# A change to a kernel

A Trainium2 kernel in raw Bass. Each change is traced through the code before it is run; then its result is given, and at the end why.

## The inputs

From the reference program:

~~~python
kernel_name = 'mk_macaron_d2_jaxref_r8_b773a1'
~~~

The reference program's inputs, by name, type and shape:

~~~text
L0_attn_x: float32 [8, 512, 256]
L0_attn_Wq: float32 [256, 256]
L0_attn_bq: float32 [256]
L0_attn_Wk: float32 [256, 256]
L0_attn_bk: float32 [256]
L0_attn_Wv: float32 [256, 256]
L0_attn_bv: float32 [256]
L0_attn_Wo: float32 [256, 256]
L0_attn_bo: float32 [256]
L0_ffn_gate_w: float32 [16, 256]
L0_ffn_sgate_w: float32 [1, 256]
L0_ffn_w13: float32 [16, 352, 256]
L0_ffn_w2: float32 [16, 256, 176]
L0_ffn_shared_gate_up_w: float32 [1408, 256]
L0_ffn_shared_down_w: float32 [256, 704]
L1_attn_S_n: float32 [2, 256]
L1_attn_W_Q: float32 [256, 256]
L1_attn_hh_b: float32 [256]
L1_attn_gn_weight: float32 [256]
L1_attn_gn_bias: float32 [256]
L1_ffn_W: float32 [256, 256]
L1_ffn_b: float32 [256]
L1_ffn_lora_A: float32 [8, 16, 256]
L1_ffn_lora_B: float32 [8, 256, 16]
L1_ffn_gate_w: float32 [8, 256]
L1_ffn_gate_b: float32 [8]
~~~

## The kernel

This version passes the check below. Parts that the changes do not touch are left out, as marked.

~~~python
from contextlib import ExitStack
import concourse.bass as bass
import numpy as np
from concourse import mybir
# ... lines 5 to 10 stand in the diff
P = 128
B, T, E = 8, 512, 256
TILES = T // P
KT = E // P
NE, TOPK = 16, 4
# ... lines 16 to 21 stand in the diff
ROWS = STACK + 3
LE, LK, R = 8, 2, 16
LR = LE * R
LCOLS = E + LR + LE
RD = 64
G, GC = 32, 8
# ... lines 28 to 30 left out
class Chain:
    def __init__(self, eng, sem, per, need):
        self.eng, self.sem, self.per, self.need = eng, sem, per, need
    def start(self, it):
        self.it, self.n = it, 0
    def step(self, ins, stand=None):
        self.n += 1
        ins.then_inc(self.sem, 1)
# ... lines 39 to 45 stand in the diff
        def sem(name):
            return ctx.enter_context(nc.semaphore(name))
        X = sb("X", [P, B * TILES, E])
        w13 = sb("w13", [P, KT, UNITS * 2 * I])
        w2 = sb("w2", [P, 2, UNITS * E])
# ... lines 51 to 60 left out
        bgate = sb("bgate", [P, LE])
        bmix = sb("bmix", [P, E])
        gnw = sb("gnw", [P, E])
        gnb = sb("gnb", [P, E])
        ident = sb("ident", [P, P])
# ... lines 66 to 72 stand in the diff
        mhalf = sb("mhalf", [P, G * TILES])
        stats = sb("stats", [P, TILES, 6])
        mv = sb("mv", [P, B * TILES, 2])
        mvb = sb("mvb", [P, TILES, 2])
        veps = sb("veps", [P, TILES])
# ... lines 78 to 89 stand in the diff
            if dt != F32:
                ap = ap.bitcast(dt)
            if len(shape) == 3:
                ap = ap.rearrange("p (a b) -> p a b", b=shape[2])
            if len(shape) == 4:
# ... lines 95 to 105 stand in the diff
        counted = []
        def sems(ph, names):
            made = {n: sem(f"{ph}_{n}") for n in names.split()}
# ... lines 109 to 118 stand in the diff
            eng.wait_ge(sem, n + 1)
        def stand(eng, sem, n):
            need(eng, sem, n)
            eng.sem_inc(s_stood, 1)
        def each_batch(eng):
            return eng.Fori(0, B)
        def ln_vector(v, s, b, with_stats=True):
            if with_stats:
                for j in range(TILES):
                    v.bn_stats(stats[:, j, :], X[:, b * TILES + j, :]).then_inc(s["stats"], 1)
                stand(v, s["stats"], (b + 1) * TILES)
                for j in range(TILES):
                    v.bn_aggr(mvb[:, j, :], stats[:, j, :]).then_inc(s["aggr"], 1)
                need(v, s["aggr"], (b + 1) * TILES)
                v.tensor_copy(mv[:, bass.ds(b * TILES, TILES), :], mvb[:, :, :]).then_inc(s["mv"], 1)
                need(v, s["rstd"], b + 1)
            need(v, s["xt"], b)
            for j in range(TILES):
                t = b * TILES + j
                v.tensor_scalar(xn[:, j, :], X[:, t, :], mv[:, t, 0:1], rstd[:, bass.ds(t, 1)],
                                ALU.subtract, ALU.mult).then_inc(s["xn"], 1)
        def ln_gpsimd(g, s, b):
# ... lines 141 to 143 left out
            g.tensor_tensor(rstd[:, bass.ds(b * TILES, TILES)], veps[:, :], mhalf[:, 0:TILES], ALU.pow).then_inc(s["rstd"], 1)
        def ln_tensor(t, s, b):
            need(t, s["xn"], (b + 1) * TILES)
            need(t, s["xnT"], b * KT)
            for k in range(KT):
                for j in range(TILES):
                    m = t.transpose(bank[k][:, j * P:(j + 1) * P], xn[:, j, k * P:(k + 1) * P], ident[:, :])
            m.then_inc(s["xt"], 1)
        def ln_scalar(a, s, b, natural=False):
            need(a, s["xt"], b + 1)
            need(a, s["prev"], b)
            for k in range(KT):
                if natural:
                    dst = xnT[:, k, :].rearrange("p (h t o) -> p h o t", h=2, o=2)
                    src = bank[k][:, :].rearrange("p (h o t) -> p h o t", h=2, o=2)
                else:
                    dst, src = xnT[:, k, :], bank[k][:, :]
                a.activation(dst, src, ACT.Copy).then_inc(s["xnT"], 1)
        used[0] = 0
        lg = part([P, TILES, NE + 1])
        lgs = part([P, TILES, NE])
        top8 = part([P, TILES, 8])
# ... lines 166 to 177 stand in the diff
                ln_tensor(t, s, b)
                need(t, s["xnT"], (b + 1) * KT)
                need(t, s["lg"], b)
                for j in range(TILES):
                    for k in range(KT):
# ... lines 183 to 199 stand in the diff
                need(v, s["prev"], b + 1)
                v.tensor_copy(lg[:, :, :], psL).then_inc(s["lg"], 1)
                stand(v, s["lg"], b + 1)
                for j in range(TILES):
                    ins = v.max(top8[:, j, :], lg[:, j, 0:NE])
                ch.step(ins, stand)
                for j in range(TILES):
# ... lines 207 to 307 stand in the diff
        qk = part([P, 2 * H, D])
        rc = part([P, 2 * H, D])
        rs = part([P, 2 * H, D])
        V = part([P, TILES, H, D + 1])
# ... lines 312 to 532 left out
        used[0] = 0
# ... lines 534 to 543 left out
        gT = part([LR, T])
        def lora_tensor(t, s):
            with each_batch(t) as b:
                ln_tensor(t, s, b)
                need(t, s["xnT"], (b + 1) * KT)
                need(t, s["x"], b * TILES)
                for j in range(TILES):
                    for k in range(KT):
                        m = t.matmul(bank[2 + j][:, 0:LCOLS], xnT[:, k, j * P:(j + 1) * P], wl[:, k, :],
                                     start=(k == 0), stop=(k == KT - 1))
                    m.then_inc(s["up"], 1)
                need(t, s["gated"], b + 1)
                for j in range(TILES):
                    m = t.transpose(bank[6][:, j * P:(j + 1) * P], gxa[:, j, :], ident[:, :])
                m.then_inc(s["tr"], 1)
                need(t, s["gT"], b + 1)
                for j in range(TILES):
                    m = t.matmul(bank[2 + j][:, 0:E], gT[:, j * P:(j + 1) * P], wlb[:, :], start=False, stop=True,
                                 skip_group_check=True)
                    m.then_inc(s["lora"], 1)
        def lora_scalar(a, s):
            with each_batch(a) as b:
                need(a, s["xt"], b + 1)
                need(a, s["up"], b * TILES)
                for k in range(KT):
                    a.activation(xnT[:, k, :], bank[k][:, :], ACT.Copy).then_inc(s["xnT"], 1)
                need(a, s["lg"], b + 1)
                a.activation(lex[:, :, :], ldiff[:, :, :], ACT.Exp).then_inc(s["ex"], 1)
                need(a, s["tr"], b + 1)
                a.activation(gT[:, :], bank[6][:, :], ACT.Copy).then_inc(s["gT"], 1)
        def lora_gpsimd(g, s):
            with each_batch(g) as b:
                ln_gpsimd(g, s, b)
        def lora_vector(v, s):
            ch = Chain(v, s["chain"], 11, need)
            with each_batch(v) as b:
# ... lines 580 to 582 left out
                for j in range(TILES):
                    ins = v.tensor_tensor(llg[:, j, :], bank[2 + j][:, E + LR:LCOLS], bgate[:, :], ALU.add)
                ch.step(ins, stand)
                for j in range(TILES):
                    ins = v.max(ltop[:, j, :], llg[:, j, :])
                ch.step(ins)
                v.tensor_tensor(ldiff[:, :, :], ltop[:, :, 1:2], ltop[:, :, 0:1], ALU.subtract).then_inc(s["lg"], 1)
                for j in range(TILES):
                    ins = v.max_index(lidx[:, j, :], ltop[:, j, :], llg[:, j, :])
                ch.step(ins)
# ... lines 593 to 599 stand in the diff
                ch.step(v.tensor_tensor(lgw[:, :, 1:2], lex[:, :, :], lgw[:, :, 0:1], ALU.mult))
                ch.step(v.tensor_tensor(loh[:, :, :, :], loh[:, :, :, :],
                                        lgw[:, :, :].unsqueeze(3).to_broadcast([P, TILES, LK, LE]), ALU.mult))
                ch.step(v.tensor_reduce(lgm[:, :, :], loh[:, :, :, :].rearrange("p j k e -> p j e k"), AX_X, ALU.add))
                for j in range(TILES):
                    ins = v.tensor_tensor(gxa[:, j, :].rearrange("p (e r) -> p e r", r=R),
                                          bank[2 + j][:, E:E + LR].rearrange("p (e r) -> p e r", r=R),
                                          lgm[:, j, :].unsqueeze(2).to_broadcast([P, LE, R]), ALU.mult)
                ins.then_inc(s["gated"], 1)
                for j in range(TILES):
                    ins = v.tensor_tensor(X[:, b * TILES + j, :], X[:, b * TILES + j, :], blh[:, :], ALU.add)
                ch.step(ins)
                for j in range(TILES):
                    t = b * TILES + j
                    need(v, s["lora"], t + 1)
                    v.scalar_tensor_tensor(out=X[:, t, :], in0=bank[2 + j][:, 0:E], scalar=0.5, in1=X[:, t, :],
                                           op0=ALU.mult, op1=ALU.add).then_inc(s["x"], 1)
                ch.end()
        used[0] = 0
# ... lines 619 to 656 left out
        def mix_vector(v):
            s = mi
            ch = Chain(v, s["chain"], 14, need)
            with each_batch(v) as b:
# ... lines 661 to 682 left out
                wide = [P, TILES * G, GC]
# ... lines 684 to 694 left out
                for c in range(KT):
                    for hf in range(2):
                        x = X[:, b * TILES + 2 * c + hf, :]
                        src = bank[6 + c][:, hf * E:(hf + 1) * E].rearrange("p (o t) -> p t o", o=2)
                        ins = v.tensor_tensor(x.rearrange("p (t o) -> p t o", o=2), x.rearrange("p (t o) -> p t o", o=2), src,
                                              ALU.add)
                    ins.then_inc(s["x"], 1)
                need(v, s["x"], (b + 1) * KT)
                ch.end()
# ... lines 704 to 727 stand in the diff
                sp.dma_start(o[b], X[:, bass.ds(b * TILES, TILES), :].rearrange("p (h o) e -> p h (o e)", o=2)).then_inc(s_out, 16)
# ... lines 729 to 734 stand in the diff
                g.dma_start(dst, d[name]).then_inc(s_w["const"], 16)
            g.dma_start(rope_a[:, :, :, :], d["rope_a"].rearrange("p (n s c) -> p n s c", n=TILES, s=2)).then_inc(s_w["const"], 16)
            g.dma_start(rope_m[:, :, :, :], d["rope_m"].rearrange("p (n s c) -> p n s c", n=TILES, s=2)).then_inc(s_w["const"], 16)
            for dst, name in BIASES:
                n = d[name].shape[0]
                g.dma_start(dst, d[name].rearrange("(a n) -> a n", a=1).to_broadcast([P, n])).then_inc(s_w["const"], 16)
            for dst, name in WEIGHTS:
                g.dma_start(dst[:, :, :], d[name].rearrange("(k p) n -> p k n", p=P)).then_inc(s_w["const"], 16)
# ... lines 743 to 803 stand in the diff
            v.wait_ge(s_w["x"], 16 * B)
            def close(ph, sem_x, n):
                need(v, sem_x, n)
# ... lines 807 to 816 stand in the diff
                elif ph == "mx":
# ... lines 818 to 832 stand in the diff
        cos = np.repeat(np.cos(ang), 2, -1)
        sin = np.stack([-np.sin(ang), np.sin(ang)], -1).reshape(cos.shape)
        return np.stack([cos, sin], -2).astype(np.float32)
    p, n = np.arange(P)[:, None], np.arange(TILES)[None, :]
# ... lines 837 to 839 left out
def kernel(**inputs):
# ... lines 841 to 861 left out
    host.update(tables())
    nc = _bacc.Bacc("TRN2", target_bir_lowering=False, num_devices=1)
    arrays, d = {}, {}
    for name, v in host.items():
# ... lines 866 to 871 stand in the diff
~~~

## The check

Each version is built for the chip and then run in the instruction-level simulator with its race detector on. The run must end, and the outputs must be finite and agree with the reference within bounds. A version can fail by a data race, a semaphore race, a deadlock, NaN or inf, wrong values, a read of memory that it has not written, or a refusal by the build. The simulator fills memory that was never written with NaN and refuses most reads of bytes that still belong to an earlier tile. The race detector takes semaphore waits and drains, with what follows from them, as order. Queue order serves between TensorE's matmuls and transposes, except in the row-tile case below; on another engine it does not order a compute instruction's write after an earlier compute instruction's read, whatever the distance. It also counts as data races, when nothing orders them, two engines on one PSUM bank and 32-partition quadrant, reads included; two matmuls from different row tiles of one tiling mode into one bank and quadrant; and two Pool instructions in which different Q7 cores both read or both write the same 16 partitions, the cores being counted from each operand's start partition. A wait on an engine's compute instruction covers its earlier compute instructions. Most reads of SBUF or PSUM bytes last written under another tensor's name are refused, padding included.

## Change 1, to the kernel above

~~~diff
--- before.py
+++ after.py
@@ -5,6 +5,7 @@
 F32 = mybir.dt.float32
 BF16 = mybir.dt.bfloat16
 U32 = mybir.dt.uint32
+I32 = mybir.dt.int32
 ALU = mybir.AluOpType
 ACT = mybir.ActivationFunctionType
 AX_X = mybir.AxisListType.X
@@ -16,6 +17,7 @@
 I = 176
 SH = 704 // I
 UNITS = NE + SH
+SLOT_TILES = B * T * TOPK // P + NE
 HK = I // 2
 H, D = 16, 16
 STACK = 6 * D
@@ -39,7 +41,7 @@
         (stand or self.need)(self.eng, self.sem, self.it * self.per + self.n)
     def end(self):
         assert self.n == self.per, self.n
-def build(nc, d, out):
+def build(nc, d, XS, YS, out):
     with ExitStack() as ctx:
         def sb(name, shape, dt=F32):
             return ctx.enter_context(nc.sbuf_tensor(name, shape, dt))[(slice(None),) * len(shape)]
@@ -66,7 +68,10 @@
         identb = sb("identb", [P, P], BF16)
         mask_qk = sb("mask_qk", [P, P], BF16)
         mask_kq = sb("mask_kq", [P, P], BF16)
-        iota16 = sb("iota16", [P, NE])
+        iota = sb("iota", [P, SLOT_TILES])
+        tri = sb("tri", [P, P], BF16)
+        ones = sb("ones", [P, P], BF16)
+        zeros = sb("zeros", [P, E])
         rope_a = sb("rope_a", [P, TILES, 2, D])
         rope_m = sb("rope_m", [P, TILES, 2, RD])
         epsc = sb("epsc", [P, G * TILES])
@@ -78,12 +83,11 @@
         rstd = sb("rstd", [P, B * TILES])
         xn = sb("xn", [P, TILES, E])
         xnT = sb("xnT", [P, KT, T])
-        ffn_coef = sb("ffn_coef", [P, B * TILES, UNITS])
         work = sb("work", [P, WORK])
         used = [0]
         def part(shape, dt=F32):
             n = int(np.prod(shape[1:]))
-            words = n if dt in (F32, U32) else (n + 1) // 2
+            words = n if dt in (F32, U32, I32) else (n + 1) // 2
             ap = work[0:shape[0], used[0]:used[0] + words]
             used[0] += words
             assert used[0] <= WORK, used[0]
@@ -95,11 +99,13 @@
                 ap = ap.rearrange("p (a b c) -> p a b c", b=shape[2], c=shape[3])
             return ap
         bank = [ctx.enter_context(nc.psum_tensor(f"bank{i}", [P, 512], F32))[:, :] for i in range(8)]
-        s_w = {n: sem(f"s_{n}") for n in ("x", "const", "ffn")}
+        s_w = {n: sem(f"s_{n}") for n in ("x", "const", "ffn", "slots")}
         s_init = sem("s_init")
         s_out = sem("s_out")
         s_pool = sem("s_pool")
         s_go = sem("s_go")
+        s_zero = sem("s_zero")
+        s_again = sem("s_again")
         s_stood = sem("s_stood")
         PHASES = ("f0", "at", "f1", "l0", "mx", "l1")
         done = {p: sem(f"done_{p}") for p in PHASES}
@@ -109,10 +115,12 @@
             counted.extend(made.values())
             return made
         PREP = "stats aggr mv veps rstd xn xt xnT prev"
-        ro = {p: sems(p + "r", PREP + " logits lg chain ex") for p in ("f0", "f1")}
-        un = {p: sems(p + "u", "xn xt xnT up act hid tr hT down acc") for p in ("f0", "f1")}
+        mo = sems("mo", PREP + " logits lg chain ex member count ichain ready sxn sfree scat gidx gat0 gat1 comb cchain "
+                  "u_xn u_xt u_xnT u_up u_act u_hid u_tr u_hT u_down u_acc "
+                  "ld0 ld1 ld2 ld3 r_tx r_xT r_up r_act r_hid r_tr r_hT r_down r_ys st0 st1 st2 st3")
+        software = (mo["scat"], mo["gat0"], mo["gat1"])
         at = sems("at", PREP + " qk v qkb vb rot_c chain split tr qkT s mx m3 m3T m3s maxrow st pexp pv osb on onT oT wo tmp x")
-        lo = {p: sems(p, PREP + " up lg chain ex gated tr gT lora x") for p in ("l0", "l1")}
+        lo = sems("lo", PREP + " up lg chain ex gated tr gT lora x")
         mi = sems("mx", PREP + " up chain th ve rs tr x")
         block = ctx.enter_context(nc.Block())
         def need(eng, sem, n):
@@ -166,12 +174,38 @@
         idx8 = part([P, TILES, 8], U32)
         idxf = part([P, TILES, 8])
         ex = part([P, TILES, NE + 1])
+        exk = part([P, TILES, TOPK])
         den = part([P, TILES])
         rden = part([P, TILES])
         onehot = part([P, TILES, TOPK, NE])
+        chosen = part([P, B * TILES * TOPK, NE], BF16)
+        chosen4 = chosen.rearrange("p (t k) e -> p t k e", k=TOPK)
+        member = part([P, B * TILES, NE], BF16)
+        wk = part([P, B * TILES, TOPK])
+        wsh = part([P, B * TILES])
+        slot = part([P, B * TILES * TOPK], U32)
+        slots16 = part([P, 2, TILES * TOPK], U32)
+        tile_e = part([P, SLOT_TILES], I32)
+        ntile = part([P, 2, NE])
+        ntile_i = part([P, NE], I32)
         sg = part([P, 2, I])
         hid = part([P, 2, I])
         hT = part([HK, 2, 2 * P])
+        xT = part([P, 2, 2 * P])
+        region_a = used[0]
+        big = part([P, SLOT_TILES * NE])
+        region_a_end = used[0]
+        used[0] = region_a
+        xs = part([P, 4, E])
+        ys = part([P, 4, E])
+        used[0] = region_a_end
+        region_b = used[0]
+        tot = part([P, 2, B * TILES, NE])
+        pos = part([P, B * TILES, NE])
+        used[0] = region_b
+        xsc = part([P, 2, TILES, E])
+        used[0] = region_b
+        got = part([P, 2, TOPK, E])
         psL = bank[2][:, 0:TILES * 32].rearrange("p (j c) -> p j c", c=32)[:, :, 0:NE + 1]
         def router_tensor(t, s):
             with each_batch(t) as b:
@@ -183,17 +217,22 @@
                         m = t.matmul(bank[2][:, j * 32:j * 32 + NE + 1], xnT[:, k, j * P:(j + 1) * P],
                                      gates_w[:, k, :], start=(k == 0), stop=(k == KT - 1))
                 m.then_inc(s["prev"], 1)
+            need(t, s["member"], 1)
+            members = member.rearrange("p t e -> p (t e)")
+            t.matmul(bank[3][:, :], tri[:, :], members, start=True, stop=True)
+            t.matmul(bank[4][:, :], ones[:, :], members, start=True, stop=True).then_inc(s["count"], 1)
         def router_scalar(a, s):
             with each_batch(a) as b:
                 ln_scalar(a, s, b)
                 need(a, s["logits"], b + 1)
-                a.activation(ex[:, :, 0:NE], lgs[:, :, :], ACT.Exp).then_inc(s["ex"], 1)
+                a.activation(ex[:, :, 0:NE], lgs[:, :, :], ACT.Exp)
+                a.activation(exk[:, :, :], idxf[:, :, 0:TOPK], ACT.Exp)
                 a.activation(ex[:, :, NE:NE + 1], lg[:, :, NE:NE + 1], ACT.Exp, scale=-1.0).then_inc(s["ex"], 1)
         def router_gpsimd(g, s):
             with each_batch(g) as b:
                 ln_gpsimd(g, s, b)
         def router_vector(v, s):
-            ch = Chain(v, s["chain"], 12, need)
+            ch = Chain(v, s["chain"], 10, need)
             with each_batch(v) as b:
                 ch.start(b)
                 ln_vector(v, s, b)
@@ -207,101 +246,315 @@
                     ins = v.max_index(idx8[:, j, :], top8[:, j, :], lg[:, j, 0:NE])
                 ch.step(ins)
                 ch.step(v.tensor_copy(idxf[:, :, :], idx8[:, :, :]))
+                ch.step(v.tensor_tensor(
+                    chosen4[:, bass.ds(b * TILES, TILES), :, :],
+                    idxf[:, :, 0:TOPK].unsqueeze(3).to_broadcast([P, TILES, TOPK, NE]),
+                    iota[:, 0:NE].unsqueeze(1).unsqueeze(1).to_broadcast([P, TILES, TOPK, NE]), ALU.is_equal))
+                v.tensor_reduce(member[:, bass.ds(b * TILES, TILES), :],
+                                chosen4[:, bass.ds(b * TILES, TILES), :, :].rearrange("p j k e -> p j e k"), AX_X, ALU.max)
                 v.tensor_tensor(lgs[:, :, :], lg[:, :, 0:NE], top8[:, :, 0:1].to_broadcast([P, TILES, NE]),
+                                ALU.subtract)
+                v.tensor_tensor(idxf[:, :, 0:TOPK], top8[:, :, 0:TOPK], top8[:, :, 0:1].to_broadcast([P, TILES, TOPK]),
                                 ALU.subtract).then_inc(s["logits"], 1)
-                ch.step(v.tensor_tensor(
-                    onehot[:, :, :, :], idxf[:, :, 0:TOPK].unsqueeze(3).to_broadcast([P, TILES, TOPK, NE]),
-                    iota16[:, :].unsqueeze(1).unsqueeze(1).to_broadcast([P, TILES, TOPK, NE]), ALU.is_equal))
-                need(v, s["ex"], 2 * b + 2)
+                need(v, s["ex"], b + 1)
                 ch.step(v.tensor_reduce(den[:, :], ex[:, :, 0:NE], AX_X, ALU.add))
                 ch.step(v.reciprocal(rden[:, :], den[:, :]))
                 ch.step(v.tensor_scalar(rden[:, :], rden[:, :], 0.5, None, ALU.mult))
-                ch.step(v.tensor_tensor(lgs[:, :, :], ex[:, :, 0:NE],
-                                        rden[:, :].unsqueeze(2).to_broadcast([P, TILES, NE]), ALU.mult))
-                ch.step(v.tensor_tensor(onehot[:, :, :, :], onehot[:, :, :, :],
-                                        lgs[:, :, :].unsqueeze(2).to_broadcast([P, TILES, TOPK, NE]), ALU.mult))
-                v.tensor_reduce(ffn_coef[:, bass.ds(b * TILES, TILES), 0:NE],
-                                onehot[:, :, :, :].rearrange("p j k e -> p j e k"), AX_X, ALU.add)
+                v.tensor_tensor(wk[:, bass.ds(b * TILES, TILES), :], exk[:, :, :],
+                                rden[:, :].unsqueeze(2).to_broadcast([P, TILES, TOPK]), ALU.mult)
                 ch.step(v.tensor_scalar(den[:, :], ex[:, :, NE], 2.0, 2.0, ALU.mult, ALU.add))
                 ch.step(v.reciprocal(rden[:, :], den[:, :]))
-                ch.step(v.tensor_copy(ffn_coef[:, bass.ds(b * TILES, TILES), NE:UNITS],
-                                      rden[:, :].unsqueeze(2).to_broadcast([P, TILES, SH])))
+                ch.step(v.tensor_copy(wsh[:, bass.ds(b * TILES, TILES)], rden[:, :]))
                 ch.end()
+            v.tensor_copy(den[:, :], rden[:, :]).then_inc(s["member"], 1)
+            c = Chain(v, s["ichain"], 24, need)
+            c.start(0)
+            need(v, s["count"], 1)
+            c.step(v.tensor_copy(tot[:, 0].rearrange("p t e -> p (t e)"), bank[4][:, :]))
+            src, n = 0, 1
+            while n < B * TILES:
+                v.tensor_copy(tot[:, 1 - src, 0:n, :], tot[:, src, 0:n, :])
+                c.step(v.tensor_tensor(tot[:, 1 - src, n:, :], tot[:, src, n:, :], tot[:, src, 0:B * TILES - n, :], ALU.add))
+                src, n = 1 - src, 2 * n
+            flat = tot[:, 1 - src].rearrange("p t e -> p (t e)")
+            c.step(v.tensor_tensor(flat, tot[:, src].rearrange("p t e -> p (t e)"), bank[4][:, :], ALU.subtract))
+            c.step(v.tensor_tensor(pos.rearrange("p t e -> p (t e)"), flat, bank[3][:, :], ALU.add))
+            c.step(v.tensor_scalar(ntile_i[:, :], tot[:, src, B * TILES - 1, :], 1.0 / P,
+                                   (P - 1.0) / P - 0.5 + 0.5 / P, ALU.mult, ALU.add))
+            c.step(v.tensor_copy(ntile[:, 0, :], ntile_i[:, :]))
+            e_src, n = 0, 1
+            while n < NE:
+                v.tensor_copy(ntile[:, 1 - e_src, 0:n], ntile[:, e_src, 0:n])
+                c.step(v.tensor_tensor(ntile[:, 1 - e_src, n:], ntile[:, e_src, n:], ntile[:, e_src, 0:NE - n], ALU.add))
+                e_src, n = 1 - e_src, 2 * n
+            ends = ntile[:, e_src, :]
+            starts = ntile[:, 1 - e_src, :]
+            c.step(v.tensor_copy(starts, ntile_i[:, :]))
+            c.step(v.tensor_tensor(starts, ends, starts, ALU.subtract))
+            c.step(v.tensor_scalar(starts, starts, float(P), None, ALU.mult))
+            c.step(v.tensor_tensor(pos[:, :, :], pos[:, :, :], starts.unsqueeze(1).to_broadcast([P, B * TILES, NE]), ALU.add))
+            picked = big[:, 0:B * TILES * TOPK * NE].rearrange("p (t k e) -> p t k e", k=TOPK, e=NE)
+            c.step(v.tensor_tensor(picked, chosen4[:, :, :, :], pos[:, :, :].unsqueeze(2).to_broadcast([P, B * TILES, TOPK, NE]),
+                                   ALU.mult))
+            slotf = tot[:, 0].rearrange("p t e -> p (t e)")[:, 0:B * TILES * TOPK]
+            c.step(v.tensor_reduce(slotf, big[:, 0:B * TILES * TOPK * NE].rearrange("p (a e) -> p a e", e=NE), AX_X, ALU.add))
+            c.step(v.tensor_copy(slot[:, :], slotf))
+            table = big[0:1, :].rearrange("p (i e) -> p i e", e=NE)
+            wide = [1, SLOT_TILES, NE]
+            c.step(v.tensor_tensor(table, iota[0:1, :].unsqueeze(2).to_broadcast(wide), ends[0:1].unsqueeze(1).to_broadcast(wide),
+                                   ALU.is_ge))
+            tef = pos.rearrange("p t e -> p (t e)")[0:1, 0:SLOT_TILES]
+            c.step(v.tensor_reduce(tef, table, AX_X, ALU.add))
+            c.step(v.tensor_scalar(tile_e[0:1, :], tef, float(NE - 1), None, ALU.min))
+            c.end()
+            v.tensor_copy(den[:, :], rden[:, :]).then_inc(s["ready"], 1)
         AHEAD = 2
-        def unit_up(t, s, u, j, e):
-            need(t, s["hid"], u + 1)
+        NU = SH * TILES
+        HALF = B // 2
+        def shared_tensor(t, s, b):
+            need(t, s["u_xn"], (b + 1) * TILES)
+            need(t, s["u_xnT"], b * KT)
             for k in range(KT):
-                m = t.matmul(bank[2 + j % 2][:, 0:2 * I], xnT[:, k, j * P:(j + 1) * P],
-                             w13[:, k, bass.ds(e * (2 * I), 2 * I)], start=(k == 0), stop=(k == KT - 1))
-            m.then_inc(s["up"], 1)
-        def unit_tr(t, s, u, j):
-            need(t, s["hid"], u + 1 + AHEAD)
-            need(t, s["hT"], u + 1)
-            for c in range(2):
-                m = t.transpose(bank[4 + j % 2][0:HK, c * P:(c + 1) * P], hid[:, j % 2, c * HK:(c + 1) * HK],
-                                ident[:, :])
-            m.then_inc(s["tr"], 1)
-        def unit_down(t, s, u, j, e):
-            need(t, s["hT"], u + 1 + AHEAD)
-            need(t, s["acc"], u + 1)
-            for c in range(2):
-                m = t.matmul(bank[6 + j % 2][:, 0:E], hT[:, j % 2, c * P:(c + 1) * P],
-                             w2[0:HK, c, bass.ds(e * E, E)], start=(c == 0), stop=(c == 1))
-            m.then_inc(s["down"], 1)
-        def units_tensor(t, s):
-            with each_batch(t) as b:
-                ln_tensor(t, s, b)
-                stand(t, s["xnT"], (b + 1) * KT)
-                with t.Fori(0, UNITS) as e:
-                    u = (b * UNITS + e) * TILES
-                    for j in range(TILES + 2):
-                        if j < TILES:
-                            unit_up(t, s, u + j, j, e)
-                        if 1 <= j <= TILES:
-                            unit_tr(t, s, u + j - 1, j - 1)
-                        if j >= 2:
-                            unit_down(t, s, u + j - 2, j - 2, e)
-        def units_scalar(a, s):
-            a.sem_inc(s["hT"], AHEAD)
-            with each_batch(a) as b:
-                need(a, s["xt"], b + 1)
-                need(a, s["up"], b * UNITS * TILES)
+                for j in range(TILES):
+                    m = t.transpose(bank[k][:, j * P:(j + 1) * P], xn[:, j, k * P:(k + 1) * P], ident[:, :])
+            m.then_inc(s["u_xt"], 1)
+            need(t, s["u_xnT"], (b + 1) * KT)
+            for q in range(NU + 2):
+                if q < NU:
+                    e, j = NE + q // TILES, q % TILES
+                    need(t, s["u_hid"], b * NU + q + 1)
+                    for k in range(KT):
+                        m = t.matmul(bank[2 + q % 2][:, 0:2 * I], xnT[:, k, j * P:(j + 1) * P],
+                                     w13[:, k, e * 2 * I:(e + 1) * 2 * I], start=(k == 0), stop=(k == KT - 1))
+                    m.then_inc(s["u_up"], 1)
+                if 1 <= q <= NU:
+                    i = q - 1
+                    need(t, s["u_hid"], b * NU + i + 1 + AHEAD)
+                    need(t, s["u_hT"], b * NU + i + 1)
+                    for c in range(2):
+                        m = t.transpose(bank[4 + i % 2][0:HK, c * P:(c + 1) * P], hid[:, i % 2, c * HK:(c + 1) * HK], ident[:, :])
+                    m.then_inc(s["u_tr"], 1)
+                if q >= 2:
+                    i = q - 2
+                    e = NE + i // TILES
+                    need(t, s["u_hT"], b * NU + i + 1 + AHEAD)
+                    need(t, s["u_acc"], b * NU + i + 1)
+                    for c in range(2):
+                        m = t.matmul(bank[6 + i % 2][:, 0:E], hT[:, i % 2, c * P:(c + 1) * P], w2[0:HK, c, e * E:(e + 1) * E],
+                                     start=(c == 0), stop=(c == 1))
+                    m.then_inc(s["u_down"], 1)
+        def shared_scalar(a, s, b):
+            need(a, s["u_xt"], b + 1)
+            need(a, s["u_up"], b * NU)
+            for k in range(KT):
+                a.activation(xnT[:, k, :], bank[k][:, :], ACT.Copy).then_inc(s["u_xnT"], 1)
+            for q in range(NU + 1):
+                if q < NU:
+                    need(a, s["u_up"], b * NU + q + 1)
+                    need(a, s["u_hid"], b * NU + q + 1)
+                    a.activation(sg[:, q % 2, :], bank[2 + q % 2][:, 0:I], ACT.Silu).then_inc(s["u_act"], 1)
+                if q >= 1:
+                    i = q - 1
+                    need(a, s["u_tr"], b * NU + i + 1 + AHEAD)
+                    need(a, s["u_down"], b * NU + i + 1)
+                    a.activation(hT[:, i % 2, :], bank[4 + i % 2][0:HK, 0:2 * P], ACT.Copy).then_inc(s["u_hT"], 1)
+        def shared_vector(v, s, b, between):
+            need(v, s["u_xt"], b)
+            for j in range(TILES):
+                t = b * TILES + j
+                v.tensor_scalar(xn[:, j, :], X[:, t, :], mv[:, t, 0:1], rstd[:, bass.ds(t, 1)],
+                                ALU.subtract, ALU.mult).then_inc(s["u_xn"], 1)
+            for q in range(NU + 2):
+                if q < NU:
+                    need(v, s["u_act"], b * NU + q + 1)
+                    need(v, s["u_tr"], b * NU + q + 1)
+                    v.scalar_tensor_tensor(out=hid[:, q % 2, :], in0=sg[:, q % 2, :], scalar=wsh[:, bass.ds(b * TILES + q % TILES, 1)],
+                                           in1=bank[2 + q % 2][:, I:2 * I], op0=ALU.mult, op1=ALU.mult).then_inc(s["u_hid"], 1)
+                if q >= 2:
+                    i = q - 2
+                    t = b * TILES + i % TILES
+                    need(v, s["u_down"], b * NU + i + 1 + AHEAD)
+                    v.tensor_tensor(X[:, t, :], X[:, t, :], bank[6 + i % 2][:, 0:E], ALU.add).then_inc(s["u_acc"], 1)
+                    between(i)
+        def scatter_vector(v, s, b, h):
+            need(v, s["sfree"], b + 1)
+            v.tensor_copy(slots16[:, h, :], slot[:, bass.ds(b * TILES * TOPK, TILES * TOPK)])
+            for j in range(TILES):
+                t = b * TILES + j
+                ins = v.tensor_scalar(xsc[:, h, j, :], X[:, t, :], mv[:, t, 0:1], rstd[:, bass.ds(t, 1)], ALU.subtract, ALU.mult)
+            ins.then_inc(s["sxn"], 1)
+        def scatter_gpsimd(g, s, b, h):
+            need(g, s["sxn"], b + 1)
+            g.sem_inc(s_stood, 1)
+            for j in range(TILES):
+                for k in range(TOPK):
+                    c = j * TOPK + k
+                    g.indirect_dma_start(XS[:, :], bass.IndirectOffsetOnAxis(slots16[:, h, c:c + 1], 0),
+                                         xsc[:, h, j, :], None).then_inc(s["scat"], 16)
+            g.wait_ge(s["scat"], (b + 1) * TILES * TOPK * 16)
+            g.sem_inc(s["sfree"], 1)
+        def gather_gpsimd(g, s, tile, q):
+            need(g, s["comb"], tile + 1)
+            g.sem_inc(s_stood, 1)
+            for k in range(TOPK):
+                c = (q % (2 * TILES)) * TOPK + k
+                idx = slots16.rearrange("p a c -> p (a c)")[:, c:c + 1]
+                g.indirect_dma_start(got[:, q % 2, k, :], None, YS[:, :], bass.IndirectOffsetOnAxis(idx, 0)).then_inc(s[f"gat{q % 2}"], 16)
+        def combine_vector(v, s, ch, i, q):
+            tile = i * 2 * TILES + q
+            v.wait_ge(s[f"gat{q % 2}"], (i * TILES + q // 2 + 1) * TOPK * 16)
+            for k in range(TOPK):
+                ins = v.scalar_tensor_tensor(out=X[:, tile, :], in0=got[:, q % 2, k, :], scalar=wk[:, tile, k:k + 1],
+                                             in1=X[:, tile, :], op0=ALU.mult, op1=ALU.add)
+                if k < TOPK - 1:
+                    ch.step(ins)
+            ins.then_inc(s["comb"], 1)
+        UNROLL = 4
+        def routed(eng, step):
+            for r in range(UNROLL):
+                step(0, r, lambda lag, r=r: 0 <= r - lag)
+            with eng.Fori(1, SLOT_TILES // UNROLL - 1) as n:
+                for r in range(UNROLL):
+                    step(n, r, lambda lag: True)
+            for r in range(UNROLL + 2):
+                n = SLOT_TILES // UNROLL - 1
+                step(n, r, lambda lag, r=r: r - lag < UNROLL)
+        def expert_of(t, i):
+            return t.value_load(tile_e[0:1, bass.ds(i, 1)], min_val=0, max_val=NE - 1)
+        def routed_tensor(t, s):
+            def turn(n, r):
+                i = n * UNROLL + r
+                need(t, s[f"ld{r % UNROLL}"], 16 * (n + r // UNROLL + 1))
+                need(t, s["r_xT"], i + 1)
                 for k in range(KT):
-                    a.activation(xnT[:, k, :], bank[k][:, :], ACT.Copy).then_inc(s["xnT"], 1)
-                with a.Fori(0, UNITS) as e:
-                    u = (b * UNITS + e) * TILES
-                    for j in range(TILES + 1):
-                        if j < TILES:
-                            need(a, s["up"], u + j + 1)
-                            need(a, s["hid"], u + j + 1)
-                            a.activation(sg[:, j % 2, :], bank[2 + j % 2][:, 0:I], ACT.Silu).then_inc(s["act"], 1)
-                        if j >= 1:
-                            i = j - 1
-                            need(a, s["tr"], u + i + 1 + AHEAD)
-                            need(a, s["down"], u + i + 1)
-                            a.activation(hT[:, i % 2, :], bank[4 + i % 2][0:HK, 0:2 * P], ACT.Copy).then_inc(s["hT"], 1)
-        def units_vector(v, s):
-            v.sem_inc(s["hid"], AHEAD)
-            v.sem_inc(s["acc"], AHEAD)
-            v.sem_inc(s["tr"], AHEAD)
-            v.sem_inc(s["down"], AHEAD)
-            with each_batch(v) as b:
-                ln_vector(v, s, b, with_stats=False)
-                with v.Fori(0, UNITS) as e:
-                    u = (b * UNITS + e) * TILES
-                    for j in range(TILES + 2):
-                        if j < TILES:
-                            need(v, s["act"], u + j + 1)
-                            need(v, s["tr"], u + j + 1)
-                            v.scalar_tensor_tensor(out=hid[:, j % 2, :], in0=sg[:, j % 2, :],
-                                                   scalar=ffn_coef[:, b * TILES + j, bass.ds(e, 1)],
-                                                   in1=bank[2 + j % 2][:, I:2 * I],
-                                                   op0=ALU.mult, op1=ALU.mult).then_inc(s["hid"], 1)
-                        if j >= 2:
-                            i = j - 2
-                            t = b * TILES + i
-                            need(v, s["down"], u + i + 1 + AHEAD)
-                            v.tensor_tensor(X[:, t, :], X[:, t, :], bank[6 + i % 2][:, 0:E], ALU.add).then_inc(s["acc"], 1)
+                    m = t.transpose(bank[r % 2][:, k * P:(k + 1) * P], xs[:, r % UNROLL, k * P:(k + 1) * P], ident[:, :])
+                m.then_inc(s["r_tx"], 1)
+            def step(n, r, has):
+                i = n * UNROLL + r
+                if has(-1):
+                    turn(n, r + 1)
+                if has(0):
+                    e = expert_of(t, i)
+                    need(t, s["r_xT"], i + 1 + AHEAD)
+                    need(t, s["r_hid"], i + 1)
+                    for k in range(KT):
+                        m = t.matmul(bank[2 + r % 2][:, 0:2 * I], xT[:, r % 2, k * P:(k + 1) * P],
+                                     w13[:, k, bass.ds(e * (2 * I), 2 * I)], start=(k == 0), stop=(k == KT - 1))
+                    m.then_inc(s["r_up"], 1)
+                if has(1):
+                    h = (r - 1) % 2
+                    need(t, s["r_hid"], i + AHEAD)
+                    need(t, s["r_hT"], i)
+                    for c in range(2):
+                        m = t.transpose(bank[4 + h][0:HK, c * P:(c + 1) * P], hid[:, h, c * HK:(c + 1) * HK], ident[:, :])
+                    m.then_inc(s["r_tr"], 1)
+                if has(2):
+                    h = r % 2
+                    e = expert_of(t, i - 2)
+                    need(t, s["r_hT"], i - 1 + AHEAD)
+                    need(t, s["r_ys"], i - 1)
+                    for c in range(2):
+                        m = t.matmul(bank[6 + h][:, 0:E], hT[:, h, c * P:(c + 1) * P], w2[0:HK, c, bass.ds(e * E, E)],
+                                     start=(c == 0), stop=(c == 1))
+                    m.then_inc(s["r_down"], 1)
+            need(t, s["u_acc"], HALF * NU + AHEAD)
+            turn(0, 0)
+            routed(t, step)
+        def routed_scalar(a, s):
+            def copy_x(n, r):
+                i = n * UNROLL + r
+                need(a, s["r_tx"], i + 1 + UNROLL)
+                need(a, s["r_up"], i + 1)
+                a.activation(xT[:, r % 2, :], bank[r % 2][:, 0:2 * P], ACT.Copy).then_inc(s["r_xT"], 1)
+            def step(n, r, has):
+                i = n * UNROLL + r
+                if has(-1):
+                    copy_x(n, r + 1)
+                if has(0):
+                    need(a, s["r_up"], i + 1 + AHEAD)
+                    need(a, s["r_hid"], i + 1)
+                    a.activation(sg[:, r % 2, :], bank[2 + r % 2][:, 0:I], ACT.Silu).then_inc(s["r_act"], 1)
+                if has(1):
+                    h = (r - 1) % 2
+                    need(a, s["r_tr"], i + AHEAD)
+                    need(a, s["r_down"], i)
+                    a.activation(hT[:, h, :], bank[4 + h][0:HK, 0:2 * P], ACT.Copy).then_inc(s["r_hT"], 1)
+            copy_x(0, 0)
+            routed(a, step)
+        def routed_vector(v, s):
+            def step(n, r, has):
+                i = n * UNROLL + r
+                if has(0):
+                    need(v, s["r_act"], i + 1)
+                    need(v, s["r_tr"], i + 1)
+                    v.tensor_tensor(hid[:, r % 2, :], sg[:, r % 2, :], bank[2 + r % 2][:, I:2 * I], ALU.mult).then_inc(s["r_hid"], 1)
+                if has(2):
+                    need(v, s["r_down"], i - 1 + AHEAD)
+                    need(v, s[f"st{(r - 2) % UNROLL}"], 16 * (n + (r - 2) // UNROLL))
+                    v.tensor_copy(ys[:, (r - 2) % UNROLL, :], bank[6 + r % 2][:, 0:E]).then_inc(s["r_ys"], 1)
+            routed(v, step)
+        def routed_sync(sp, s):
+            def load(n, r):
+                i = n * UNROLL + r
+                need(sp, s["r_tx"], i + 1)
+                sp.dma_start(xs[:, r % UNROLL, :], XS[bass.ds(i * P, P), :]).then_inc(s[f"ld{r % UNROLL}"], 16)
+            def step(n, r, has):
+                i = n * UNROLL + r
+                if has(-2):
+                    load(n, r + 2)
+                if has(2):
+                    need(sp, s["r_ys"], i - 1 + AHEAD)
+                    sp.dma_start(YS[bass.ds((i - 2) * P, P), :], ys[:, (r - 2) % UNROLL, :]).then_inc(s[f"st{(r - 2) % UNROLL}"], 16)
+            sp.wait_ge(s["scat"], 16 * B * TILES * TOPK)
+            load(0, 0)
+            load(0, 1)
+            routed(sp, step)
+        def moe_tensor(t, s):
+            router_tensor(t, s)
+            need(t, s["ready"], 1)
+            with t.Fori(0, HALF) as i:
+                shared_tensor(t, s, i)
+            routed_tensor(t, s)
+            need(t, s["r_ys"], SLOT_TILES + AHEAD)
+            with t.Fori(0, HALF) as i:
+                shared_tensor(t, s, i + HALF)
+        def moe_scalar(a, s):
+            router_scalar(a, s)
+            with a.Fori(0, HALF) as i:
+                shared_scalar(a, s, i)
+            routed_scalar(a, s)
+            with a.Fori(0, HALF) as i:
+                shared_scalar(a, s, i + HALF)
+        def moe_vector(v, s):
+            for n in ("u_hid", "u_acc", "u_tr", "u_down", "u_hT", "r_hid", "r_ys", "r_tr", "r_down", "r_hT", "r_xT", "r_up",
+                      "comb", "sfree"):
+                v.sem_inc(s[n], AHEAD)
+            v.sem_inc(s["r_tx"], UNROLL)
+            router_vector(v, s)
+            with v.Fori(0, HALF) as i:
+                scatter_vector(v, s, 2 * i, 0)
+                shared_vector(v, s, i, lambda q: scatter_vector(v, s, 2 * i + 1, 1) if q == NU // 2 else None)
+            routed_vector(v, s)
+            ch = Chain(v, s["cchain"], 2 * TILES * (TOPK - 1), need)
+            with v.Fori(0, HALF) as i:
+                ch.start(i)
+                v.tensor_copy(slots16.rearrange("p a c -> p (a c)"),
+                              slot[:, bass.ds(i * 2 * TILES * TOPK, 2 * TILES * TOPK)]).then_inc(s["gidx"], 1)
+                shared_vector(v, s, i + HALF,
+                              lambda q: combine_vector(v, s, ch, i, q // 2) if q % 2 else None)
+                ch.end()
+        def moe_gpsimd(g, s):
+            router_gpsimd(g, s)
+            g.wait_ge(s_w["slots"], 16)
+            with g.Fori(0, HALF) as i:
+                for h in range(2):
+                    scatter_gpsimd(g, s, 2 * i + h, h)
+            for r in range(UNROLL):
+                need(g, s[f"st{r}"], 16 * SLOT_TILES // UNROLL)
+            with g.Fori(0, HALF) as i:
+                need(g, s["gidx"], i + 1)
+                for q in range(2 * TILES):
+                    gather_gpsimd(g, s, i * 2 * TILES + q, q)
         used[0] = 0
         QT, KTt = (w2[:, i, 0:H * T // 2].bitcast(BF16).rearrange("p (h t) -> p h t", t=T) for i in range(2))
         stk = part([P, 2 * H, STACK], BF16)
@@ -593,7 +846,7 @@
                 ch.step(v.tensor_copy(lidxf[:, :, :], lidx[:, :, :]))
                 ch.step(v.tensor_tensor(
                     loh[:, :, :, :], lidxf[:, :, 0:LK].unsqueeze(3).to_broadcast([P, TILES, LK, LE]),
-                    iota16[:, 0:LE].unsqueeze(1).unsqueeze(1).to_broadcast([P, TILES, LK, LE]), ALU.is_equal))
+                    iota[:, 0:LE].unsqueeze(1).unsqueeze(1).to_broadcast([P, TILES, LK, LE]), ALU.is_equal))
                 need(v, s["ex"], b + 1)
                 ch.step(v.tensor_scalar(ldiff[:, :, :], lex[:, :, :], 1.0, None, ALU.add))
                 ch.step(v.reciprocal(lgw[:, :, 0:1], ldiff[:, :, :]))
@@ -704,24 +957,39 @@
         INIT = 2
         mask_f = (hh[:, 0, 0:P], hh[:, 1, 0:P])
         BIASES = ((bqkv[:, :], "bqkv"), (bo[:, :], "bo"), (bl[:, :], "bl"), (bgate[:, :], "bgate"), (bmix[:, :], "bmix"),
-                  (gnw[:, :], "gnw"), (gnb[:, :], "gnb"), (iota16[:, :], "iota16"))
+                  (gnw[:, :], "gnw"), (gnb[:, :], "gnb"), (iota[:, :], "iota"))
         WEIGHTS = ((wqkv, "wqkv"), (wo, "wo"), (wl, "wl"), (wmix, "wmix"))
         CONSTS = 16 * (3 + 2 + len(BIASES) + len(WEIGHTS) + 1)
+        def restart(sp, s):
+            for c in s.values():
+                sp.sem_clear(c)
+                if c not in software:
+                    sp.sem_inc(c, 1)
+            sp.sem_inc(s_again, 1)
         @block.sync
         def _(sp):
             x = d["L0_attn_x"].rearrange("b (h p o) e -> b p h (o e)", h=2, o=2)
             for b in range(B):
                 sp.dma_start(X[:, bass.ds(b * TILES, TILES), :].rearrange("p (h o) e -> p h (o e)", o=2), x[b]).then_inc(s_w["x"], 16)
             for c in counted:
-                sp.sem_inc(c, 1)
+                if c not in software:
+                    sp.sem_inc(c, 1)
             sp.sem_inc(s_go, 1)
+            sp.wait_ge(s_zero, 1)
+            sp.dma_start(XS.rearrange("(i p) e -> p i e", p=P), zeros[:, :].unsqueeze(1).to_broadcast([P, SLOT_TILES, E]))\
+              .then_inc(s_w["slots"], 16)
             for dst, name in ((gates_w, "gates_w"), (w13, "w13")):
                 sp.dma_start(dst[:, :, :], d[name].rearrange("(k p) n -> p k n", p=P)).then_inc(s_w["ffn"], 16)
             sp.dma_start(w2[0:HK, :, :], d["w2"].rearrange("(k p) n -> p k n", p=HK)).then_inc(s_w["ffn"], 16)
+            routed_sync(sp, mo)
             sp.wait_ge(done["f0"], 1)
+            restart(sp, mo)
             attn_sync(sp)
             sp.wait_ge(done["at"], 1)
             sp.dma_start(w2[0:HK, :, :], d["w2"].rearrange("(k p) n -> p k n", p=HK)).then_inc(s_w["ffn"], 16)
+            routed_sync(sp, mo)
+            sp.wait_ge(done["l0"], 1)
+            restart(sp, lo)
             sp.wait_ge(done["l1"], 1)
             o = out.rearrange("b (h p o) e -> b p h (o e)", h=2, o=2)
             for b in range(B):
@@ -729,6 +997,7 @@
             sp.wait_ge(s_out, 16 * B)
         @block.gpsimd
         def _(g):
+            g.memset(zeros[:, :], 0.0).then_inc(s_zero, 1)
             g.memset(epsc[:, :], EPS).then_inc(s_pool, 1)
             g.memset(mhalf[:, :], -0.5).then_inc(s_pool, 1)
             for dst, name in ((ident, "ident"), (mask_f[0], "mask_qk"), (mask_f[1], "mask_kq")):
@@ -743,61 +1012,63 @@
             g.dma_start(wlb[:, :], d["wlb"]).then_inc(s_w["const"], 16)
             g.wait_ge(s_pool, 2)
             g.wait_ge(s_go, 1)
-            router_gpsimd(g, ro["f0"])
+            moe_gpsimd(g, mo)
             g.wait_ge(done["f0"], 1)
             attn_gpsimd(g)
             g.wait_ge(done["at"], 1)
-            router_gpsimd(g, ro["f1"])
+            g.wait_ge(s_again, 1)
+            moe_gpsimd(g, mo)
             g.wait_ge(done["f1"], 1)
-            lora_gpsimd(g, lo["l0"])
+            lora_gpsimd(g, lo)
             g.wait_ge(done["l0"], 1)
             mix_gpsimd(g)
             g.wait_ge(done["mx"], 1)
-            lora_gpsimd(g, lo["l1"])
+            g.wait_ge(s_again, 2)
+            lora_gpsimd(g, lo)
         @block.scalar
         def _(a):
             a.wait_ge(s_go, 1)
-            router_scalar(a, ro["f0"])
-            units_scalar(a, un["f0"])
+            moe_scalar(a, mo)
             a.wait_ge(done["f0"], 1)
             attn_scalar(a)
             a.wait_ge(done["at"], 1)
-            router_scalar(a, ro["f1"])
-            units_scalar(a, un["f1"])
+            a.wait_ge(s_again, 1)
+            moe_scalar(a, mo)
             a.wait_ge(done["f1"], 1)
-            lora_scalar(a, lo["l0"])
+            lora_scalar(a, lo)
             a.wait_ge(done["l0"], 1)
             mix_scalar(a)
             a.wait_ge(done["mx"], 1)
-            lora_scalar(a, lo["l1"])
+            a.wait_ge(s_again, 2)
+            lora_scalar(a, lo)
         @block.tensor
         def _(t):
             t.wait_ge(s_w["const"], CONSTS)
             t.wait_ge(s_w["ffn"], 48)
             t.wait_ge(s_init, INIT)
             t.wait_ge(s_go, 1)
-            router_tensor(t, ro["f0"])
-            need(t, ro["f0"]["lg"], B)
-            units_tensor(t, un["f0"])
+            moe_tensor(t, mo)
             t.wait_ge(done["f0"], 1)
             attn_tensor(t)
             t.wait_ge(done["at"], 1)
-            router_tensor(t, ro["f1"])
-            need(t, ro["f1"]["lg"], B)
+            t.wait_ge(s_again, 1)
             t.wait_ge(s_w["ffn"], 64)
-            units_tensor(t, un["f1"])
+            moe_tensor(t, mo)
             t.wait_ge(done["f1"], 1)
-            lora_tensor(t, lo["l0"])
+            lora_tensor(t, lo)
             t.wait_ge(done["l0"], 1)
             mix_tensor(t)
             t.wait_ge(done["mx"], 1)
-            lora_tensor(t, lo["l1"])
+            t.wait_ge(s_again, 2)
+            lora_tensor(t, lo)
         @block.vector
         def _(v):
             v.wait_ge(s_w["const"], CONSTS)
             v.wait_ge(s_go, 1)
             v.tensor_copy(identb[:, :], ident[:, :])
             v.tensor_copy(mask_qk[:, :], mask_f[0])
+            v.memset(ones[:, :], 1.0)
+            v.tensor_scalar(tri[:, :], mask_f[0], 0.0, None, ALU.is_lt)
             v.tensor_copy(mask_kq[:, :], mask_f[1]).then_inc(s_init, 1)
             v.tensor_scalar(blh[:, :], bl[:, :], 0.5, None, ALU.mult).then_inc(s_init, 1)
             v.wait_ge(s_init, INIT)
@@ -807,10 +1078,12 @@
                 v.tensor_copy(stats[:, 0, 0:1], mv[:, 0, 0:1]).then_inc(done[ph], 1)
                 v.wait_ge(done[ph], 1)
             for ph in ("f0", "at", "f1", "l0", "mx", "l1"):
+                if ph in ("f1", "l1"):
+                    v.wait_ge(s_again, 1 if ph == "f1" else 2)
                 if ph in ("f0", "f1"):
-                    router_vector(v, ro[ph])
-                    units_vector(v, un[ph])
-                    close(ph, un[ph]["acc"], B * UNITS * TILES + AHEAD)
+                    moe_vector(v, mo)
+                    need(v, mo["comb"], B * TILES + AHEAD)
+                    close(ph, mo["u_acc"], B * NU + AHEAD)
                 elif ph == "at":
                     attn_vector(v)
                     close(ph, at["x"], B * TILES)
@@ -818,15 +1091,15 @@
                     mix_vector(v)
                     close(ph, mi["x"], B * KT)
                 else:
-                    lora_vector(v, lo[ph])
-                    close(ph, lo[ph]["x"], B * TILES)
+                    lora_vector(v, lo)
+                    close(ph, lo["x"], B * TILES)
 def tables():
     c = {}
     c["ident"] = np.eye(P, dtype=np.float32)
     q, k = np.arange(P)[:, None], np.arange(P)[None, :]
     c["mask_qk"] = np.where(k > q, np.float32(NEG), np.float32(0))
     c["mask_kq"] = np.ascontiguousarray(c["mask_qk"].T)
-    c["iota16"] = np.arange(NE, dtype=np.float32)
+    c["iota"] = np.arange(SLOT_TILES, dtype=np.float32)
     def rope(pos, dim):
         inv = (np.float32(1) / np.power(np.float32(10000.0), np.arange(0, dim, 2, dtype=np.float32) / np.float32(dim))).astype(np.float32)
         ang = pos.astype(np.float32)[..., None] * inv
@@ -866,6 +1139,7 @@
         arrays[f"in_{name}"] = _np.ascontiguousarray(v)
         d[name] = nc.dram_tensor(f"in_{name}", v.shape, _mybir.dt.from_np(v.dtype), kind="ExternalInput").ap()
     out = nc.dram_tensor("out_x", (B, T, E), F32, kind="ExternalOutput").ap()
-    build(nc, d, out)
+    XS, YS = (nc.dram_tensor(n, (SLOT_TILES * P, E), F32, kind="Internal").ap() for n in ("slots_in", "slots_out"))
+    build(nc, d, XS, YS, out)
     r = _run(nc, [arrays], core_ids=[0])
     return r.results[0]["out_x"]
~~~

### Trace

1. Hunks in order.
- Names: I32 and SLOT_TILES = 8·512·4/128 + 16 = 144.
- `iota16` becomes `iota` [P,144]; `tri`, `ones`, `zeros` are added; `ffn_coef` goes.
- Semaphores: one set `mo` replaces `ro` and `un` for both FFN phases, `lo` becomes one set, and `s_zero`, `s_again` are new.
- `work` parts: `chosen`, `member`, `wk`, `wsh`, `slot`, `slots16`, `tile_e`, with overlays `big`/`xs`,`ys` and `tot`,`pos`/`xsc`/`got`.
- The router stores choices and weights; banks 3 and 4 take counts; an index chain of 24 steps builds slots.
- The unit loop splits into shared units, scatter, 144 routed tiles, gather and combine.
- Sync: XS zeroing, `routed_sync`, `restart`. The engine blocks call the moe functions. DRAM tensors XS and YS are new.

2. Router chain. The steps are max, max_index, idxf, chosen, den, reciprocal, 0.5, den, reciprocal, wsh: 10, as declared. Is `idxf` overwritten while still read? `chosen` reads it inside a `ch.step`, which waits. ScalarE's `exk` read precedes the `ex` increment, and `need(v, s["ex"], b + 1)` stands before the next batch rewrites it. `wk` reads `rden`; the following `den` step waits past it before the reciprocal rewrites `rden`. All closed.

3. Counts. `tri` is 1 where k > q, so the matmul counts earlier partitions. Output is 32·16 = 512 fp32, one bank. `tri` and `ones` precede the `s_init` increment on VectorE, and TensorE waits INIT. The index chain counts 1 + 5 + 3 + 1 + 4 + 3 + 1 + 3 + 3 = 24. The rounding constant is 0.49609375: a total of 128 gives 1.496 and a total of 129 gives 1.504, so a ceiling follows from round-to-nearest; the Trainium skill does not say how the int32 conversion rounds. `big` holds 2304 words; `picked` needs 2048 and `xs`+`ys` 2048.

4. Restart. Can `restart(sp, mo)` clear a semaphore still waited on? `done["f0"]` follows waits on `comb` and `u_acc`. The last gathers, downs and hT copies all precede these; stores were waited on by Pool through `st{r}` ≥ 577. Re-entry waits `s_again`. `scat`, `gat0`, `gat1` start at 0 and use a raw `wait_ge`. VectorE's AHEAD increments precede `member` and `ready`, so later waits cannot be met by the wrong increments.

5. Routed pipeline. First trip: `load(0,0)` needs r_tx ≥ 2 and has 1 + 4. `turn(0,0)` needs ld0 ≥ 17. Tile i = 70: up needs r_hid ≥ 72, which is 3 + 69, so hid 68 is done and bank 2 is free. Down of tile 68 needs r_hT ≥ 72, 3 + 69, its own copy. Ys of tile 68 waits the slot's earlier stores. Epilogue n = 35, r to 5: has(0) for r < 4, has(2) for r < 6, ending with tile 143. No cycle appears.

6. Scatter against shared. Iteration i scatters batches 2i and 2i+1 while shared units modify batch i. At i = 0 batch 0 is normalised first, and its first `u_acc` write waits on a down that depends on later `u_xn` increments, so the read is ordered. Batch 1 is read before iteration 1 modifies it. `sfree` needs ≥ b + 2 with 3 initial, so scatter b − 2 has landed before reuse of `xsc[:, h]`.

7. Gather. The overlay of `got` on `xsc` is safe: Pool itself waited `scat`. Each `gat` semaphore has one group of four in flight because the gather of tile n waits `comb` ≥ n + 2, real count n − 1, so combine n − 2 is done. The `slots16` rewrite follows all eight combines of the previous iteration.

8. Combine against shared, the last place. In the second half, shared works batch i + 4 and combine works tiles 8i to 8i + 7.
- i = 0: shared 16–19, combine 0–7. Disjoint.
- i = 2: shared 24–27, combine 16–23. Disjoint.
- i = 3: shared 28–31, combine 24–31. These overlap.

The `xn` normalisation is read before any combine there, so values in program order are right; addition order is harmless. The question is whether VectorE's two updates of one X tile are ordered by a wait.

9. Take i = 3, local q. `between(i)` runs just after
`v.tensor_tensor(X[:, t, :], X[:, t, :], bank[6 + i % 2][:, 0:E], ALU.add).then_inc(s["u_acc"], 1)`.
At local 15, t = 28 + 15 % 4 = 31. Then `combine_vector(..., q // 2)` with q = 15 gives 7, so tile = 3·8 + 7 = 31. The next VectorE instruction is `v.scalar_tensor_tensor(out=X[:, tile, :], ... in1=X[:, tile, :], ...)`, reading and rewriting the bytes just written.

The only wait between them is `v.wait_ge(s[f"gat{q % 2}"], ...)`, gat1 ≥ 16·64 = 1024. The gather of tile 31 was released by comb ≥ 33 with 3 initial, that is, 30 combines, tiles 0–29. Combine 29 was issued at local 11, before the add at local 15. So the wait can be met without that add having completed. No `need` on `u_acc` by VectorE stands there; that comes only in `close`.

10. The same at other tiles of this iteration. Local 9: combine tile 28, last written by the add at local 8. VectorE has waited for down 9, which needs `u_acc` ≥ b·16 + 11 with 3 initial: adds 0–7 of the batch. Add 8 is not covered; `u_act` and `u_tr` at q = 11 reach back only to hid 9, issued before add 8. Local 13: combine 30 ends with an unwaited `comb` increment, and the add at local 14 rewrites X[30] after waiting down 14, which covers adds to 12 only. Local 11, tile 29, is covered, since down 11 requires add 9.

11. Does VectorE's queue close it? The Trainium skill's Vector engine page states that the DRAIN does not make a same-engine read after write safe, with a semaphore, an intervening operation or forced strict ordering removing the stale reads on hardware. Tile 31 has no VectorE operation between. The check's detector counts waits and drains as order; no such wait exists here.

12. Weighing. The slot arithmetic, pipelines and restart close on the printed lines; rounding is unconfirmed, and WORK is left out. The fault that stands is VectorE's unsynchronised add-then-combine on X at the last second-half iteration of f0, structural on every schedule, first at tile 28 and plainest at tile 31. The forecast is a data race.

Verdict before the run: it fails with a data race (chance of passing: 9 in 100).

### Result

The version failed with a data race.

~~~text
RaceCondition: Single-core race (core 0)
READ(X) without proper synchronization with prior op WRITE(X) which is DVE instruction #1033, but this READ is only synchronized with DVE instructions through #1032.
Prior Instruction I-7804 : DVE TensorTensor wait:S[mo_u_down]>=R[DVE_tmp_7798] out=[dt.float32@X_set:R[DVE_tmp_7433][[8192, 128], [1, 256]]] in=[dt.float32@X_set:R[DVE_tmp_7433][[8192, 128], [1, 256]], dt.float32@bank6_set:[[512, 128], [1, 256]]] op=AluOpType.add  update:S[mo_u_acc]++1
Current Instruction I-7827 : DVE TensorScalarPtr out=[dt.float32@X_set:R[DVE_tmp_7825][[8192, 128], [1, 256]]] in=[dt.float32@work_set+6400:[[10000, 128], [1, 256]], dt.float32@work_set:R[DVE_tmp_7834][[10000, 128], [1, 1]], dt.float32@X_set:R[DVE_tmp_7825][[8192, 128], [1, 256]]] op0=AluOpType.mult reverse0=False op1=AluOpType.add reverse1=False apply_transpose=False is_tensor_scalar_addr=False is_scalar_tensor_tensor=True is_tensor_tensor_scan=False negate_second_output=False  update:S[mo_cchain]++1
  Fil
~~~

## Trying a fix

Steps 9 and 10 found it. The message's `mo_u_down` wait, `mo_cchain` update and `work_set+6400` fit tile 28: add 8 is likely #1033, hid 10 #1032. A repair needs a `u_acc` wait before each combine and a `comb` wait after it, since add 14 rewrites tile 30.

~~~diff
--- before.py
+++ after.py
@@ -404,4 +404,5 @@
             tile = i * 2 * TILES + q
             v.wait_ge(s[f"gat{q % 2}"], (i * TILES + q // 2 + 1) * TOPK * 16)
+            need(v, s["u_acc"], (i + HALF) * NU + 2 * q + 2 + AHEAD)
             for k in range(TOPK):
                 ins = v.scalar_tensor_tensor(out=X[:, tile, :], in0=got[:, q % 2, k, :], scalar=wk[:, tile, k:k + 1],
@@ -410,4 +411,5 @@
                     ch.step(ins)
             ins.then_inc(s["comb"], 1)
+            need(v, s["comb"], tile + 1 + AHEAD)
         UNROLL = 4
         def routed(eng, step):
~~~

Combine q follows local add 2q + 1, so 2q + 2 adds of the batch plus `AHEAD` name exactly the increments already issued; the `comb` count does likewise for the tile just combined. Both waits are on earlier VectorE work, so neither can deadlock, and both precede `done`, hence the restart. What the race may still hide is the reuse of the semaphores in f1 and l1 and the final values, including the int32 rounding of the tile counts. Chance of passing: 85 in 100.

The patched version deadlocked.

~~~text
DeadlockException: Deadlock detected!
simulate(): machine quiescent with 5 timeline(s) still parked — deadlock:
  The program has branches, so an instruction said to be still to come may never run.
  Core 0: PL is stuck at I-1023 (DMACopy, kernel.py:392): it waits for descriptor-ring space: Sem138 is 0 and must be >= 1024.
  Core 0: SP is stuck at I-426 (EventSemaphore, just before kernel.py:502): mo_scat (Sem136) is 1552 and must be >= 2048. PL I-1020 (DMACopy, kernel.py:392) adds 16 on each pass of its loop, and PL is stuck in that loop at I-1023; 31 more instructions would add to it.
  Core 0: PE is stuck at I-5435 (EventSemaphore, just before kernel.py:432): mo_ld0 (Sem152) is 1 and must be >= 17. SP I-427 (DMACopy, kernel.py:502) would add 16, but comes 1 instruction after I-426, where SP is stuck; 2 more instructions would add to it.
[cut]
~~~

### A second try, on top of the first

The race is gone; a fault that it hid now shows. Pool waits for descriptor-ring space until Sem138 reaches 1024. With `mo_scat` as Sem136, the order of names likely makes Sem138 `gat0`. Its f0 total is 16 even tiles, four gathers each, 16 per gather: 1024. `restart(sp, mo)` then clears it, so in f1 the ring entries left by those gathers can never be seen as complete. Pool stops after 97 scatters, 1552 of 2048; SP waits on `scat` and TensorE on `ld0`. The line at fault is `sp.sem_clear(c)`, applied to `software` too. A repair must leave `scat`, `gat0` and `gat1` uncleared and add f0's totals, 2048, 1024 and 1024, to f1's waits. That needs no further semaphore. The message is cut after its third stuck engine.

~~~diff
--- before.py
+++ after.py
@@ -120,4 +120,5 @@
                   "ld0 ld1 ld2 ld3 r_tx r_xT r_up r_act r_hid r_tr r_hT r_down r_ys st0 st1 st2 st3")
         software = (mo["scat"], mo["gat0"], mo["gat1"])
+        again = dict(mo, past=1)
         at = sems("at", PREP + " qk v qkb vb rot_c chain split tr qkT s mx m3 m3T m3s maxrow st pexp pv osb on onT oT wo tmp x")
         lo = sems("lo", PREP + " up lg chain ex gated tr gT lora x")
@@ -392,5 +393,5 @@
                     g.indirect_dma_start(XS[:, :], bass.IndirectOffsetOnAxis(slots16[:, h, c:c + 1], 0),
                                          xsc[:, h, j, :], None).then_inc(s["scat"], 16)
-            g.wait_ge(s["scat"], (b + 1) * TILES * TOPK * 16)
+            g.wait_ge(s["scat"], (b + 1 + s.get("past", 0) * B) * TILES * TOPK * 16)
             g.sem_inc(s["sfree"], 1)
         def gather_gpsimd(g, s, tile, q):
@@ -403,5 +404,6 @@
         def combine_vector(v, s, ch, i, q):
             tile = i * 2 * TILES + q
-            v.wait_ge(s[f"gat{q % 2}"], (i * TILES + q // 2 + 1) * TOPK * 16)
+            past = s.get("past", 0) * (B * TILES // 2)
+            v.wait_ge(s[f"gat{q % 2}"], (i * TILES + q // 2 + 1 + past) * TOPK * 16)
             need(v, s["u_acc"], (i + HALF) * NU + 2 * q + 2 + AHEAD)
             for k in range(TOPK):
@@ -508,5 +510,5 @@
                     need(sp, s["r_ys"], i - 1 + AHEAD)
                     sp.dma_start(YS[bass.ds((i - 2) * P, P), :], ys[:, (r - 2) % UNROLL, :]).then_inc(s[f"st{(r - 2) % UNROLL}"], 16)
-            sp.wait_ge(s["scat"], 16 * B * TILES * TOPK)
+            sp.wait_ge(s["scat"], 16 * B * TILES * TOPK * (1 + s.get("past", 0)))
             load(0, 0)
             load(0, 1)
@@ -965,6 +967,6 @@
         def restart(sp, s):
             for c in s.values():
-                sp.sem_clear(c)
                 if c not in software:
+                    sp.sem_clear(c)
                     sp.sem_inc(c, 1)
             sp.sem_inc(s_again, 1)
@@ -990,5 +992,5 @@
             sp.wait_ge(done["at"], 1)
             sp.dma_start(w2[0:HK, :, :], d["w2"].rearrange("(k p) n -> p k n", p=HK)).then_inc(s_w["ffn"], 16)
-            routed_sync(sp, mo)
+            routed_sync(sp, again)
             sp.wait_ge(done["l0"], 1)
             restart(sp, lo)
@@ -1020,5 +1022,5 @@
             g.wait_ge(done["at"], 1)
             g.wait_ge(s_again, 1)
-            moe_gpsimd(g, mo)
+            moe_gpsimd(g, again)
             g.wait_ge(done["f1"], 1)
             lora_gpsimd(g, lo)
@@ -1084,5 +1086,5 @@
                     v.wait_ge(s_again, 1 if ph == "f1" else 2)
                 if ph in ("f0", "f1"):
-                    moe_vector(v, mo)
+                    moe_vector(v, again if ph == "f1" else mo)
                     need(v, mo["comb"], B * TILES + AHEAD)
                     close(ph, mo["u_acc"], B * NU + AHEAD)
~~~

The three semaphores now only rise: `scat` from 2048 to 4096, each `gat` from 1024 to 2048. Ring waits left from f0 are therefore already met, and f1's shifted waits count the same scatters and gathers as before. The restart of the others is unchanged, and `past` is only in the dictionary `again`, which `restart` never walks. Open risks are the rest of f1, the second use of `lo`, and the final values, with the int32 rounding among them. Chance of passing: 82 in 100.

The patched version passed the check.

The pass confirms both repairs and bears out the offsets. The `u_acc` and `comb` waits cure the race but add more order than needed, since the tile ranges meet only at i = 3; neither was tested alone. The second patch gives up only the clearing of `scat`, `gat0` and `gat1`. The message names only Sem138 for the ring wait. That it is `gat0` is read from the order of names, and `mo_ld0` at Sem152 fits that count from `mo_scat` at Sem136. That `gat1` must not be cleared either follows from the same rule; neither it nor `scat` was tried alone; a second set of the three for f1 would also meet it, so the try's "must" was too strong. The patched version was not run on a chip.

## Why change 1 failed

The check's rule takes waits and drains as order, and not VectorE's queue. Before the change one loop updated X, and a tile came round again only four adds later; its wait on `down`, which needs earlier `acc` counts, reached the previous add. Combines came in between without such a distance.

The second rule is that Pool's DMAs reclaim descriptor-ring space by the counts of earlier DMAs' completion semaphores. Such a semaphore may not be cleared while a ring entry still refers to it. Before the change the kernel cleared no semaphore: each FFN phase had its own set.

Chip harm from the race is unclear. The Trainium skill's Vector engine page finds same-engine read-after-write unsafe without a semaphore, yet one intervening operation removed the stale reads, and two stand before the reported combine. Tile 31 has none, but its full-tile read is not the tail read measured there.

The trace in hindsight. Step 10 decided the race: add 8 against the combine of tile 28, with down 9 covering adds 0 to 7. Step 9's tile 31 uses bank7, so it is a sibling and not the reported pair. Step 10's second fault, combine 30's last write before add 14, is removed in the patched version by the `comb` wait.

Step 12 counted the restart as closed, and the first try's run contradicts that. Step 4 asked who still waits on a cleared semaphore among the written waits, and noted that `scat`, `gat0` and `gat1` start at 0, but left out Pool's own wait for ring space. The rounding doubt of step 3 did no harm in this check: the patched version passed with the constant unchanged.

To carry over. When two loops on VectorE are interleaved and both update one buffer in place, find the trip where their tile ranges meet and check that a wait or a drain orders the other loop's last access before each read and each write; waits on other engines can reach one instruction short. Before a semaphore is cleared for reuse, count the waits that no line shows, such as Pool's wait for descriptor-ring space.
